# A change to a kernel

A Trainium2 kernel in raw Bass. Each change is traced through the code before it is run; then its result is given, and at the end why.

## The kernel

This version passes the check below. Parts that the changes do not touch are left out, as marked.

~~~python
from contextlib import ExitStack
import concourse.bass as bass
from concourse import mybir
F32 = mybir.dt.float32
F32R = mybir.dt.float32r
BF16 = mybir.dt.bfloat16
ALU = mybir.AluOpType
ACT = mybir.ActivationFunctionType
AX = mybir.AxisListType
ds = bass.ds
P = 128
HI, LO = 0, 1
PARTS = ((HI, HI), (LO, HI), (HI, LO))
# ... lines 14 to 16 left out
def run_steps(eng, step, total, period, first, ahead):
    loops = (total - first - ahead) // period
    for k in range(first):
        step(0, k)
    with eng.Fori(0, loops) as it:
        for k in range(first, first + period):
            step(it, k)
    for k in range(first, total - loops * period):
        step(loops, k)
def first_then_loop(eng, step, total):
    step(0)
    with eng.Fori(1, total) as i:
# ... lines 29 to 31 left out
def sandwich_kernel(nc, x_d, qkv1_d, wo1_d, qkvo2_d, ln_w_d, gate_d, moe_d, stack_d, out_d):
    B, TB, D = x_d.shape
# ... lines 34 to 40 stand in the diff
    E = gate_d.shape[2]
    EI = 176
    MG, _, MGC, _ = moe_d.shape
    TOPK = 4
    SCALE1 = float(DH1) ** -0.5
    SCALE2 = 192.0 ** -0.5
    WQKV2 = 3 * C * P
    QOFF = [0]
    for kj in range(TPB):
        QOFF.append(QOFF[-1] + TB - P * kj)
    POFF = [P * qi * (qi + 1) // 2 for qi in range(TPB + 1)]
    CAUSAL = QOFF[TPB]
    ctx = ExitStack()
    with ctx:
        def sb(stack, name, shape, dt=F32):
            return stack.enter_context(nc.sbuf_tensor(name, shape, dt))
        def sem(name):
            return ctx.enter_context(nc.semaphore(name))
        bank = [ctx.enter_context(nc.psum_tensor(f"bank{i}", [P, 512], F32)) for i in range(8)]
# ... lines 60 to 62 left out
        xT = sb(ctx, "xT", [P, 2, C, B * TB], F32R)
        ident = sb(ctx, "ident", [P, P])
        ident_b = sb(ctx, "ident_b", [P, P], BF16)
        mask_f = sb(ctx, "mask_f", [P, P])
        mask_b = sb(ctx, "mask_b", [P, P], BF16)
        ln_w = sb(ctx, "ln_w", [P, 2, C])
# ... lines 69 to 76 stand in the diff
        v1 = hs[:, :, :].rearrange("p t d -> p (t d)").rearrange("p (g k n) -> p g k n", g=G1, k=TPB)
        oT1 = acc[:, :, :].rearrange("p c t -> p (c t)").rearrange("p (g t) -> p g t", g=G1)
        q1_hl = xT[:, :, :, :].rearrange("p a c t -> p (a c t)").rearrange("p (g a t) -> p g a t", g=G1, a=2)
        with ExitStack() as l1:
            k1_hl = sb(l1, "k1_hl", [P, G1, 2, TB], F32R)
            v1_pad = sb(l1, "v1_pad", [P, TPB, GH, P])
            p1 = sb(l1, "p1", [P, 2, CAUSAL])
            pT1 = sb(l1, "pT1", [P, CAUSAL])
            stk = sb(l1, "stk", [P, 2, 2, TB], F32R)
            sel_raw = sb(l1, "sel_raw", [P, 16 * P])
# ... lines 87 to 102 stand in the diff
            stat2 = sb(l2, "stat2", [P, 3, 2, TPB])
        with ExitStack() as l3:
            xn2 = sb(l3, "xn2", [P, T, D])
            moe_hl = sb(l3, "moe_hl", [P, MGC, 2, 3 * C * P], F32R)
            sel_c = sb(l3, "sel_c", [64, MGC, P], F32R)
            sel_f = sb(l3, "sel_f", [64, MG, MGC, P])
# ... lines 109 to 116 left out
        x_in = [sem(f"x_in{b}") for b in range(B)]
        w1_in = sem("w1_in"); wo1_in = sem("wo1_in"); sel_in = sem("sel_in"); small_in = sem("small_in")
# ... lines 119 to 126 left out
        a1_exp = sem("a1_exp"); a1_rcp = sem("a1_rcp"); a1_norm = sem("a1_norm"); a1_t = sem("a1_t")
        a1_pta = sem("a1_pta"); a1_ptd = sem("a1_ptd"); a1_pv = sem("a1_pv"); a1_vpad = sem("a1_vpad")
        a1_zero = sem("a1_zero"); a1_o = sem("a1_o")
        m_y = sem("m_y"); m_ys = sem("m_ys"); m_u = sem("m_u"); m_nrm = sem("m_nrm"); m_x1 = sem("m_x1")
        m_hs = sem("m_hs"); m_xn = sem("m_xn"); m_tp = sem("m_tp"); m_hi = sem("m_hi"); m_lo = sem("m_lo")
        b_rawqkv = sem("b_rawqkv"); b_rawo = sem("b_rawo"); b_wqkv = sem("b_wqkv"); b_wo = sem("b_wo")
        b_qkv = sem("b_qkv"); b_hi = sem("b_hi"); b_lo = sem("b_lo"); b_s = sem("b_s"); b_max = sem("b_max")
        b_exp = sem("b_exp"); b_rcp = sem("b_rcp"); b_norm = sem("b_norm"); b_t = sem("b_t")
        b_pth = sem("b_pth"); b_ptl = sem("b_ptl"); b_pv = sem("b_pv"); b_oh = sem("b_oh"); b_ol = sem("b_ol")
        b_e = sem("b_e"); b_acc = sem("b_acc")
        r_tp = sem("r_tp"); r_hid = sem("r_hid"); r_xn = sem("r_xn"); r_tp2 = sem("r_tp2"); r_hi = sem("r_hi")
        r_lo = sem("r_lo"); r_lg = sem("r_lg"); r_sub = sem("r_sub"); r_exp = sem("r_exp"); r_w = sem("r_w")
        r_tp3 = sem("r_tp3"); r_wh = sem("r_wh"); r_wl = sem("r_wl"); r_gate = sem("r_gate")
        r_sel = sem("r_sel"); r_zero = sem("r_zero")
        e_raw = sem("e_raw"); e_split = sem("e_split"); e_g = sem("e_g"); e_w = sem("e_w"); e_u = sem("e_u")
        e_silu = sem("e_silu"); e_sw = sem("e_sw"); e_h = sem("e_h"); e_hh = sem("e_hh"); e_hlo = sem("e_hlo")
# ... lines 143 to 153 stand in the diff
                pool.sem_inc(pool_met, 1)
        def f32(ap):
            return ap.bitcast(F32)
# ... lines 157 to 162 stand in the diff
        u_out = xn2
        @block.sync
        def _(sp):
# ... lines 166 to 188 stand in the diff
                sp.wait_ge(e_split, g * MGC)
                sp.dma_start(raw_moe[:, :, :], moe_d[ds(g, 1)].rearrange("a p c n -> p (a c) n"))\
                    .then_inc(e_raw, 16)
            for b in range(B):
                sp.wait_ge(f_out, b + 1)
                sp.dma_start(out_d[b].rearrange("(j p) d -> p j d", p=P),
                             u_out[:, TPB * b:TPB * (b + 1), :]).then_inc(stored, 16)
            sp.wait_ge(stored, 16 * B)
        @block.gpsimd
        def _(pool):
# ... lines 199 to 216 left out
            def step1(it, k):
# ... lines 218 to 220 left out
                if not isinstance(n, int) or (n >= 2 and n + GH - 2 < N1):
                    pool_wait(pool, a1_pv, (n - 1) * TPB)
# ... lines 223 to 226 left out
            pool.memset(acc[:, :, :], 0.0).then_inc(b_acc0, 1)
            meet(pool, 2)
            def split2(raw, hl, count, done):
                pool.tensor_copy(hl[:, HI, :], raw[:, :]).then_inc(b_half, 1)
                pool_wait(pool, b_half, count)
                pool.tensor_tensor(hl[:, LO, :], raw[:, :], f32(hl[:, HI, :]), ALU.subtract).then_inc(done, 1)
            pool_wait(pool, b_rawqkv, 16)
            split2(raw_qkv, w2_hl, 1, b_wqkv)
# ... lines 235 to 255 stand in the diff
            pool.wait_ge(r_sel, 1)
            cnt = 1
            for half in range(2):
                part = sel_f[32 * half:32 * half + 32, :, :, :].rearrange("p g c n -> p (g c n)")
                width = MG * MGC * P
                for base, sign in ((0, 1), (EI - 1, -1)):
                    pool.affine_select(out=part, in_=part, compare_op=ALU.is_ge, fill=0.0, base=base,
                                       pattern=[[sign, width]], channel_multiplier=-sign * EI).then_inc(r_sel, 1)
# ... lines 264 to 277 stand in the diff
                n = it * PER3 + k
                static = isinstance(n, int)
                if not static or n < NE:
                    pool_wait(pool, e_hh, n + 1)
                    pool.tensor_tensor(h_hl[:, k % 2, LO, :], h_t[:, k % 2, :], f32(h_hl[:, k % 2, HI, :]),
                                       ALU.subtract).then_inc(e_hlo, 1)
                m = k - 2
                if 0 <= m < PER3 and m // MGC == B - 1 and (not static or it + 1 < MG):
# ... lines 286 to 292 stand in the diff
            roots = [0]
            def take_root():
# ... lines 295 to 299 left out
            act.activation(sel[:, :], sel_raw[:, :], ACT.Copy).then_inc(sel_ok, 1)
            act.wait_ge(gate_in, 16)
            act.activation(gate_hl[:, HI, :, :], gate_raw[:, :, :], ACT.Copy).then_inc(gate_ok, 1)
            def project(b):
                for c in range(C):
# ... lines 305 to 307 left out
                    act.activation(xT1[:, c, :], bank[c][:, :], ACT.Copy).then_inc(ph1_xT, 1)
# ... lines 309 to 313 left out
                for i in range(2):
                    act.wait_ge(ph1_mm, b * 6 + (5 + i))
                    for c in range(C):
                        ins = act.activation(
                            v1[:, b * 2 + c, 2 * i:2 * i + 2, :],
                            bank[6 + i][:, :].rearrange("p (j c n) -> p c j n", j=2, c=C)[:, c], ACT.Copy)
                    ins.then_inc(ph1_v, 1)
            first_then_loop(act, project, B)
            meet(act, 0)
# ... lines 323 to 329 stand in the diff
                if static and n == 0:
# ... lines 331 to 340 stand in the diff
                    kj = TPB - 1 - t
# ... lines 342 to 348 stand in the diff
                    exp(0)
                    exp(1)
                if values:
                    take_pt(1)
                if softmax:
# ... lines 354 to 357 left out
                if k % 2 == 0 and (not static or n // 2 + 1 < N1 // 2):
                    if not static or n >= 2:
                        act.wait_ge(a1_s, n * TPB)
# ... lines 361 to 371 left out
            for b in range(B):
                for c in range(C):
                    act.wait_ge(m_tp, b * C + c + 1)
                    act.activation(xT[:, HI, c, TB * b:TB * (b + 1)], bank[b * C + c][:, :], ACT.Copy,
# ... lines 376 to 424 stand in the diff
                    act.wait_ge(r_tp2, b * C + c + 1)
                    act.activation(xT[:, HI, c, TB * b:TB * (b + 1)], bank[b * C + c][:, :], ACT.Copy,
                                   scale=ln_w[:, 1, c:c + 1]).then_inc(r_hi, 1)
            act.wait_ge(r_sub, 1)
            act.activation(pr[:, :, :], lg[:, :, :], ACT.Exp).then_inc(r_exp, 1)
            act.wait_ge(r_zero, 1)
            for b in range(B):
# ... lines 432 to 440 stand in the diff
                act.activation(h_s[:, k % 2, :], bank[k % 2][:, :], ACT.Silu).then_inc(e_silu, 1)
                act.wait_ge(e_h, n + 1)
# ... lines 443 to 449 stand in the diff
            links = [0]
            def link(*instructions):
                for ins in instructions:
                    ins.then_inc(chain, 1)
# ... lines 454 to 486 left out
            def project(b):
                if later(b):
                    dve.wait_ge(ph1_tp, b * C)
                for j in range(TPB):
                    dve.tensor_scalar(xn1[:, j, :], x_sb[:, b * TPB + j, :], sm[:, 0, ds(b * TPB + j, 1)],
                                      sm[:, 1, ds(b * TPB + j, 1)], ALU.subtract, ALU.mult).then_inc(ph1_xn, 1)
                for m in range(4):
                    dst, scale = (q1_hl, SCALE1) if m < 2 else (k1_hl, 1.0)
# ... lines 495 to 500 left out
            def step1(it, k):
                n = it * GH + k
                static = isinstance(n, int)
# ... lines 504 to 518 stand in the diff
                    row_max(1)
                if values:
                    take_pt(0)
                if softmax:
# ... lines 523 to 526 left out
                if softmax:
                    dve.wait_ge(a1_exp, n * TPB + TPB)
                    dve.reciprocal(stat1[:, 2, k % 2, :], stat1[:, 1, k % 2, :]).then_inc(a1_rcp, 1)
                    dve.wait_ge(a1_rcp, n + 1)
                    for t in range(TPB):
                        qi = TPB - 1 - t
                        pt = p1[:, k % 2, POFF[qi]:POFF[qi + 1]]
                        dve.tensor_scalar(pt, pt, stat1[:, 2, k % 2, t:t + 1], None, ALU.mult)\
# ... lines 535 to 541 stand in the diff
                dve.wait_ge(m_ys, g + 1)
                link(*[dve.bn_stats(st6[:, i, :], y_sb[:, i, :]) for i in (2 * g, 2 * g + 1)])
            row_stats(LN_EPS)
            link(*[dve.tensor_scalar(u_sb[:, i, :], y_sb[:, i, :], mean[:, i:i + 1], rstd[:, i:i + 1],
                                     ALU.subtract, ALU.mult) for i in range(T)])
# ... lines 547 to 554 left out
            for i in range(T):
                dve.tensor_scalar(y_sb[:, i, :], hs[:, i, :], rstd[:, i:i + 1], None, ALU.mult).then_inc(m_xn, 1)
            dve.wait_ge(small_in, 16)
            for b in range(B):
                for c in range(C):
                    dve.wait_ge(m_hi, b * C + c + 1)
                    cols = slice(TB * b, TB * (b + 1))
                    dve.scalar_tensor_tensor(xT[:, LO, c, cols], bank[b * C + c][:, :], ln_w[:, 0, c:c + 1],
# ... lines 563 to 587 stand in the diff
                            dve.wait_ge(b_acc0, 1)
# ... lines 589 to 610 stand in the diff
                two = hs[:, 2 * g:2 * g + 2, :].rearrange("p j d -> p (j d)")
                dve.tensor_tensor(two, two, bank[g][:, :], ALU.add).then_inc(r_hid, 1)
# ... lines 613 to 615 left out
            for i in range(T):
                dve.tensor_scalar(xn2[:, i, :], hs[:, i, :], rstd[:, i:i + 1], None, ALU.mult).then_inc(r_xn, 1)
            for b in range(B):
                for c in range(C):
                    dve.wait_ge(r_hi, b * C + c + 1)
                    cols = slice(TB * b, TB * (b + 1))
                    dve.scalar_tensor_tensor(xT[:, LO, c, cols], bank[b * C + c][:, :], ln_w[:, 1, c:c + 1],
                                             f32(xT[:, HI, c, cols]), ALU.mult, ALU.subtract).then_inc(r_lo, 1)
# ... lines 624 to 691 left out
        def _(pe):
            def product(out, pairs, start=True, stop=True, **kw):
# ... lines 694 to 701 stand in the diff
            def project(b):
                pe.wait_ge(ph1_xn, b * TPB + TPB)
                if later(b):
                    pe.wait_ge(ph1_xT, b * C)
                for c in range(C):
                    for j in range(TPB):
                        ins = pe.transpose(bank[c][:, P * j:P * (j + 1)], xn1[:, j, P * c:P * (c + 1)], ident[:, :])
                    ins.then_inc(ph1_tp, 1)
# ... lines 710 to 717 left out
                for i in range(2):
                    for j in (0, 1):
                        rows = slice(P * (2 * i + j), P * (2 * i + j + 1))
                        ins = product(bank[6 + i][:, D * j:D * (j + 1)],
                                      [(xT1[:, c, rows], qkv1[:, c, 2 * D:3 * D]) for c in range(C)])
                    ins.then_inc(ph1_mm, 1)
            first_then_loop(pe, project, B)
            pe.wait_ge(sel_ok, 1)
# ... lines 726 to 732 stand in the diff
                n = it * GH + k
                static = isinstance(n, int)
                softmax, values = not static or n < N1, not static or n >= 1
                head, prev = k % GH, (k - 1) % GH
                if static and n == 0:
                    stack(0, 0)
                def scores(t):
                    qi = TPB - 1 - t
# ... lines 741 to 753 stand in the diff
                    if not static or n >= 2 or t >= 2:
# ... lines 755 to 761 stand in the diff
                def values_of(t):
                    kj = TPB - 1 - t
                    pe.wait_ge(a1_pta if t % 2 else a1_ptd, n * 2 + (t // 2 - 1))
                    if t == 0:
# ... lines 766 to 772 stand in the diff
                    scores(0)
                    scores(1)
                if values:
                    turn(0)
# ... lines 777 to 787 stand in the diff
                    values_of(2)
                    values_of(3)
                if k % 2 == 0 and (not static or n // 2 + 1 < N1 // 2):
                    pe.wait_ge(a1_stk, n + 2)
                    stack(it + (k + 2) // GH, (k // 2 + 1) % PAIRS1)
            run_steps(pe, step1, N1 + 1, GH, 2, 5)
            meet(pe, 1)
            pe.wait_ge(wo1_in, 16)
            for g in range(T // 2):
                for r in range(2):
                    b, j = divmod(2 * g + r, TPB)
                    ins = product(bank[g][:, D * r:D * (r + 1)],
                                  [(oT1[:, 2 * b + c, P * j:P * (j + 1)], wo1[:, c, :]) for c in range(C)])
                ins.then_inc(m_y, 1)
            def turn_all(src, ready, done):
                for b in range(B):
                    pe.wait_ge(ready, TPB * (b + 1))
                    for c in range(C):
                        for j in range(TPB):
                            ins = pe.transpose(bank[b * C + c][:, P * j:P * (j + 1)],
                                               src[:, TPB * b + j, P * c:P * (c + 1)], ident[:, :])
                        ins.then_inc(done, 1)
            def turn_acc(done):
                for g in range(T // 2):
                    for r in range(2):
                        for c in range(C):
                            i = 2 * g + r
                            ins = pe.transpose(bank[g][:, D * r + P * c:D * r + P * (c + 1)],
                                               acc[:, c, P * i:P * (i + 1)], ident[:, :])
                    ins.then_inc(done, 1)
            pe.wait_ge(m_ys, T // 2)
# ... lines 819 to 845 stand in the diff
                    kj = TPB - 1 - t
# ... lines 847 to 907 stand in the diff
            turn_all(xn2, r_xn, r_tp2)
            pe.wait_ge(r_lo, B * C)
            pe.wait_ge(gate_lo, 1)
            for i in range(T):
                ins = product(bank[0][:, E * i:E * (i + 1)],
                              [(xT[:, s, c, P * i:P * (i + 1)], gate_hl[:, m, c, :])
                               for c in range(C) for s, m in PARTS])
            ins.then_inc(r_lg, 1)
            pe.wait_ge(r_w, 2)
            for b in range(B):
                for j in range(TPB):
                    ins = pe.transpose(bank[1 + b][0:E + 2, P * j:P * (j + 1)], wtok[:, TPB * b + j, :], ident[:, :])
                ins.then_inc(r_tp3, 1)
# ... lines 921 to 953 left out
def kernel(**inputs):
# ... lines 955 to 958 left out
    D = x.shape[2]
    C = D // P
    def rows(w):
        w = np.asarray(w)
        return w.T.reshape(w.shape[1] // P, P, w.shape[0]).transpose(1, 0, 2)
    qkv1 = np.concatenate([rows(inputs[f"L0_attn_{n}"]) for n in ("Wq", "Wk", "Wv")], axis=2)
    wo1 = rows(inputs["L0_attn_Wo"])
    q_w, kv_w = rows(inputs["L0_ffn_q_w"]), rows(inputs["L0_ffn_kv_w"])
    H2 = 16
    q_w = q_w.reshape(P, C, H2, 192)[..., :P]
# ... lines 969 to 976 stand in the diff
    sh1, sh2 = np.asarray(inputs["L0_ffn_sh_gu_w"]), np.asarray(inputs["L0_ffn_sh_down_w"])
    EI, SI = w1.shape[1] // 2, sh2.shape[1]
    MG, MGC = 5, 5
    pad = np.zeros((MG * MGC * P - w1.shape[0] * EI - SI, D), w1.dtype)
    g_w = rows(np.concatenate([w1[:, :EI].reshape(-1, D), sh1[:SI], pad]))
    u_w = rows(np.concatenate([w1[:, EI:].reshape(-1, D), sh1[SI:], pad]))
# ... lines 983 to 986 left out
    for pair in range(4):
# ... lines 988 to 1002 left out
~~~

## The check

Each version is built for the chip and then run in the instruction-level simulator with its race detector on. The run must end, and the outputs must be finite and agree with the reference within bounds. A version can fail by a data race, a semaphore race, a deadlock, NaN or inf, wrong values, a read of memory that it has not written, or a refusal by the build. The simulator fills memory that was never written with NaN and refuses most reads of bytes that still belong to an earlier tile. The race detector takes semaphore waits and drains, with what follows from them, as order. Queue order serves between TensorE's matmuls and transposes, except in the row-tile case below; on another engine it does not order a compute instruction's write after an earlier compute instruction's read, whatever the distance. It also counts as data races, when nothing orders them, two engines on one PSUM bank and 32-partition quadrant, reads included; two matmuls from different row tiles of one tiling mode into one bank and quadrant; and two Pool instructions in which different Q7 cores both read or both write the same 16 partitions, the cores being counted from each operand's start partition. A wait on an engine's compute instruction covers its earlier compute instructions. Most reads of SBUF or PSUM bytes last written under another tensor's name are refused, padding included.

## Change 1, to the kernel above

~~~diff
--- before.py
+++ after.py
@@ -34,7 +34,7 @@
     C = D // P
     T = B * TB // P
     TPB = TB // P
-    H1, H2 = 16, qkvo2_d.shape[0]
+    H1, H2 = 16, 2 * qkvo2_d.shape[0]
     DH1 = D // H1
     GH = P // DH1
     G1 = B * H1 // GH
@@ -69,8 +69,8 @@
         gate_raw = sb(ctx, "gate_raw", [P, C, E])
         gate_hl = sb(ctx, "gate_hl", [P, 2, C, E], F32R)
         wo1 = sb(ctx, "wo1", [P, C, D])
-        raw_qkv = sb(ctx, "raw_qkv", [P, WQKV2])
-        raw_o = sb(ctx, "raw_o", [P, D])
+        raw_qkv = sb(ctx, "raw_qkv", [P, 2 * WQKV2])
+        raw_o = sb(ctx, "raw_o", [P, 2 * D])
         raw_moe = sb(ctx, "raw_moe", [P, MGC, 3 * C * P])
         st6 = sb(ctx, "st6", [P, T, 6])
         sm = sb(ctx, "sm", [P, 12, T])
@@ -87,16 +87,16 @@
             sel = sb(l1, "sel", [P, 16 * P], F32R)
             xn1 = sb(l1, "xn1", [P, TPB, D])
             xT1 = sb(l1, "xT1", [P, C, TB])
-            qkv1 = sb(l1, "qkv1", [P, C, 3 * D])
+            qkv1 = p1[:, :, :].rearrange("p a n -> p (a n)")[:, 0:C * 3 * D].rearrange("p (c n) -> p c n", c=C)
             stat1 = sb(l1, "stat1", [P, 3, 2, TPB])
         with ExitStack() as l12:
             y_sb = sb(l12, "y_sb", [P, T, D])
             u_sb = sb(l12, "u_sb", [P, T, D])
         with ExitStack() as l2:
-            w2_hl = sb(l2, "w2_hl", [P, 2, WQKV2], F32R)
-            wo2_hl = sb(l2, "wo2_hl", [P, 2, D], F32R)
+            w2_hl = sb(l2, "w2_hl", [P, 2, 2 * WQKV2], F32R)
+            wo2_hl = sb(l2, "wo2_hl", [P, 2, 2 * D], F32R)
             qk2 = sb(l2, "qk2", [P, 2, 2, TB], F32R)
-            v2 = sb(l2, "v2", [P, 2, 2, TB], F32R)
+            v2 = sb(l2, "v2", [P, 2, 2, TPB, 2 * P], F32R)
             p2 = sb(l2, "p2", [P, 2, CAUSAL])
             pT2 = sb(l2, "pT2", [P, 2, CAUSAL], F32R)
             o2 = sb(l2, "o2", [P, 2, TB], F32R)
@@ -143,11 +143,20 @@
         e_dn = sem("e_dn"); e_acc = sem("e_acc")
         f_tp = sem("f_tp"); f_y = sem("f_y"); f_u = sem("f_u"); f_nrm = sem("f_nrm"); f_out = sem("f_out")
         stored = sem("stored")
-        b_half = sem("b_half"); b_acc0 = sem("b_acc0"); e_half = sem("e_half"); gate_ok = sem("gate_ok"); gate_lo = sem("gate_lo"); gate_in = sem("gate_in")
+        b_half = sem("b_half"); b_acc0 = sem("b_acc0"); e_half = sem("e_half"); e_sel = sem("e_sel"); gate_ok = sem("gate_ok"); gate_lo = sem("gate_lo"); gate_in = sem("gate_in")
         fence = [sem(f"fence{i}") for i in range(4)]
         def meet(eng, i):
             eng.drain().then_inc(fence[i], 1)
             eng.wait_ge(fence[i], 5)
+        S1_BANK, S1_COL = (0, 1, 2, 2), (0, 0, 0, 2 * P)
+        PT1_BANK, STK_BANK, O1_BANK = (3, 4), (5, 6), 7
+        def s1(t):
+            return bank[S1_BANK[t]][:, S1_COL[t]:S1_COL[t] + P * (TPB - t)]
+        def s2(t):
+            return bank[t][:, 0:P * (TPB - t)]
+        def v2_half(k, part):
+            j = 2 - 2 * (k % 2)
+            return v2[:, k // 2 % 2, part, j:j + 2, :].rearrange("p j n -> p (j n)")
         def pool_wait(pool, sem_, value):
             pool.wait_ge(sem_, value)
             if not isinstance(value, int):
@@ -157,6 +166,7 @@
         block = ctx.enter_context(nc.Block())
         PAIRS1 = GH // 2
         N1 = G1 * GH
+        PER2 = 2 * B
         N2 = H2 * B
         PER3 = B * MGC
         NE = MG * PER3
@@ -166,23 +176,23 @@
             for b in range(B):
                 sp.dma_start(x_sb[:, TPB * b:TPB * (b + 1), :],
                              x_d[b].rearrange("(j p) d -> p j d", p=P)).then_inc(x_in[b], 16)
-            sp.dma_start(qkv1[:, :, :], qkv1_d).then_inc(w1_in, 16)
+            sp.dma_start(qkv1, qkv1_d).then_inc(w1_in, 16)
             sp.dma_start(sel_raw[:, :], stack_d).then_inc(sel_in, 16)
             sp.dma_start(wo1[:, :, :], wo1_d).then_inc(wo1_in, 16)
             sp.dma_start(ln_w[:, :, :], ln_w_d).then_inc(small_in, 16)
             sp.dma_start(gate_raw[:, :, :], gate_d).then_inc(gate_in, 16)
-            sp.dma_start(raw_qkv[:, :], qkvo2_d[0, :, 0:WQKV2]).then_inc(b_rawqkv, 16)
-            sp.dma_start(raw_o[:, :], qkvo2_d[0, :, WQKV2:]).then_inc(b_rawo, 16)
+            sp.dma_start(raw_qkv[:, :], qkvo2_d[0, :, 0:2 * WQKV2]).then_inc(b_rawqkv, 16)
+            sp.dma_start(raw_o[:, :], qkvo2_d[0, :, 2 * WQKV2:]).then_inc(b_rawo, 16)
             sp.dma_start(raw_moe[:, :, :], moe_d[0]).then_inc(e_raw, 16)
             meet(sp, 0)
             meet(sp, 1)
             meet(sp, 2)
-            with sp.Fori(1, H2) as h:
+            with sp.Fori(1, H2 // 2) as h:
                 sp.wait_ge(b_wqkv, h * 1)
-                sp.dma_start(raw_qkv[:, :], qkvo2_d[ds(h, 1), :, 0:WQKV2].rearrange("a p n -> p (a n)"))\
+                sp.dma_start(raw_qkv[:, :], qkvo2_d[ds(h, 1), :, 0:2 * WQKV2].rearrange("a p n -> p (a n)"))\
                     .then_inc(b_rawqkv, 16)
                 sp.wait_ge(b_wo, h * 1)
-                sp.dma_start(raw_o[:, :], qkvo2_d[ds(h, 1), :, WQKV2:].rearrange("a p n -> p (a n)"))\
+                sp.dma_start(raw_o[:, :], qkvo2_d[ds(h, 1), :, 2 * WQKV2:].rearrange("a p n -> p (a n)"))\
                     .then_inc(b_rawo, 16)
             meet(sp, 3)
             with sp.Fori(1, MG) as g:
@@ -235,21 +245,21 @@
             pool_wait(pool, b_rawo, 16)
             split2(raw_o, wo2_hl, 2, b_wo)
             def step2(it, k):
-                n = it * B + k
+                n = it * PER2 + k
                 static = isinstance(n, int)
-                if static and n >= N2:
+                if static and n >= N2 + 2:
                     return
-                if k % B == B - 1 and (not static or n + 1 < N2):
-                    head = it + (k + 1) // B
-                    pool_wait(pool, b_rawqkv, head * 16 + 16)
+                if k % PER2 == PER2 - 1 and (not static or n + 1 < N2):
+                    pair = it + (k + 1) // PER2
+                    pool_wait(pool, b_rawqkv, pair * 16 + 16)
                     pool_wait(pool, b_qkv, n * 3 + 3)
-                    split2(raw_qkv, w2_hl, head * 2 + 1, b_wqkv)
-                if k % B == 1 and (not static or n > B):
-                    head = it + k // B
-                    pool_wait(pool, b_rawo, head * 16 + 16)
+                    split2(raw_qkv, w2_hl, pair * 2 + 1, b_wqkv)
+                if k % PER2 == 1 and (not static or PER2 < n < N2):
+                    pair = it + k // PER2
+                    pool_wait(pool, b_rawo, pair * 16 + 16)
                     pool_wait(pool, b_e, (n - 1) * C)
-                    split2(raw_o, wo2_hl, head * 2 + 2, b_wo)
-            run_steps(pool, step2, N2, B, 2, 2)
+                    split2(raw_o, wo2_hl, pair * 2 + 2, b_wo)
+            run_steps(pool, step2, N2, PER2, 2, 2)
             meet(pool, 3)
             pool.memset(sel_f[:, :, :, :], 1.0).then_inc(r_sel, 1)
             pool.memset(f32(wT[:, :]), 0.0).then_inc(r_zero, 1)
@@ -264,14 +274,13 @@
                     cnt += 1
                     pool.wait_ge(r_sel, cnt)
             def split_moe(g, c, count):
-                pool.tensor_copy(sel_c[:, c, :], sel_f[:, g, c, :]).then_inc(e_half, 1)
-                pool.tensor_copy(moe_hl[:, c, HI, :], raw_moe[:, c, :]).then_inc(e_half, 1)
+                pool.tensor_copy(sel_c[:, c, :], sel_f[:, g, c, :]).then_inc(e_sel, 1)
                 pool_wait(pool, e_half, count)
                 pool.tensor_tensor(moe_hl[:, c, LO, :], raw_moe[:, c, :], f32(moe_hl[:, c, HI, :]),
                                    ALU.subtract).then_inc(e_split, 1)
             pool_wait(pool, e_raw, 16)
             for c in range(MGC):
-                split_moe(0, c, 2 * c + 2)
+                split_moe(0, c, c + 1)
             pool.wait_ge(r_tp, T // 2)
             pool.memset(acc[:, :, :], 0.0).then_inc(r_zero, 1)
             def step3(it, k):
@@ -286,7 +295,7 @@
                     c = m % MGC
                     pool_wait(pool, e_raw, it * 16 + 32)
                     pool_wait(pool, e_dn, (n - 1) * C)
-                    split_moe(it + 1, c, it * (2 * MGC) + (2 * MGC + 2 * c + 2))
+                    split_moe(it + 1, c, it * MGC + (MGC + c + 1))
             run_steps(pool, step3, NE + 2, PER3, 2, 4)
         @block.scalar
         def _(act):
@@ -323,7 +332,7 @@
             def take_stack(m_par, count):
                 for w in range(2):
                     act.wait_ge(a1_sel, count + w + 1)
-                    act.activation(stk[:, m_par, w, :], bank[4 + w][:, :], ACT.Copy).then_inc(a1_stk, 1)
+                    act.activation(stk[:, m_par, w, :], bank[STK_BANK[w]][:, :], ACT.Copy).then_inc(a1_stk, 1)
             def step1(it, k):
                 n = it * GH + k
                 static = isinstance(n, int)
@@ -331,10 +340,10 @@
                     take_stack(0, 0)
                 def exp(t):
                     qi = TPB - 1 - t
-                    act.wait_ge(a1_max, n * TPB + (t + 1))
+                    act.wait_ge(a1_max, n * TPB + (t + 1 if t < 2 else TPB))
                     if t == 0 and (not static or n >= 2):
                         act.wait_ge(a1_t, (n - 1) * TPB)
-                    act.activation(p1[:, k % 2, POFF[qi]:POFF[qi + 1]], bank[t % 2][:, 0:P * (qi + 1)], ACT.Exp,
+                    act.activation(p1[:, k % 2, POFF[qi]:POFF[qi + 1]], s1(t), ACT.Exp,
                                    bias=stat1[:, 0, k % 2, t:t + 1],
                                    accum_out=stat1[:, 1, k % 2, t:t + 1]).then_inc(a1_exp, 1)
                 def take_pt(t):
@@ -342,7 +351,7 @@
                     act.wait_ge(a1_t, n * TPB + (t + 1 - TPB))
                     if not static or n >= 2:
                         act.wait_ge(a1_pv, n * TPB + (t + 1 - 2 * TPB))
-                    act.activation(pT1[:, QOFF[kj]:QOFF[kj + 1]], bank[2 + t % 2][:, 0:TB - P * kj], ACT.Copy)\
+                    act.activation(pT1[:, QOFF[kj]:QOFF[kj + 1]], bank[PT1_BANK[t % 2]][:, 0:TB - P * kj], ACT.Copy)\
                        .then_inc(a1_pta, 1)
                 softmax, values = not static or n < N1, not static or n >= 1
                 if softmax:
@@ -376,49 +385,51 @@
                                    scale=ln_w[:, 0, c:c + 1]).then_inc(m_hi, 1)
             meet(act, 2)
             def step2(it, k):
-                n = it * B + k
+                n = it * PER2 + k
                 static = isinstance(n, int)
-                par = (k - 1) % 2
-                if not static or n < N2:
+                here, prev = not static or n < N2, not static or 1 <= n <= N2
+                if here:
                     for i in range(3):
                         act.wait_ge(b_qkv, n * 3 + (i + 1))
                         if i == 0 and (not static or n >= 1):
                             act.wait_ge(b_s, n * TPB)
-                        if i == 2 and (not static or n >= 2):
-                            act.wait_ge(b_pv, (n - 1) * TPB)
-                        dst = v2[:, k % 2, HI, :] if i == 2 else qk2[:, i, HI, :]
+                        if i == 2 and k % 2 == 0 and (not static or n >= 4):
+                            act.wait_ge(b_pv, (n - 2) * TPB)
+                        dst = v2_half(k, HI) if i == 2 else qk2[:, i, HI, :]
                         act.activation(dst, bank[4 + i][:, :], ACT.Copy, scale=(SCALE2 if i == 0 else 1.0))\
                            .then_inc(b_hi, 1)
-                for t in range(TPB):
-                    if not static or 1 <= n <= N2:
+                if prev:
+                    for t in range(TPB):
                         kj = TPB - 1 - t
                         act.wait_ge(b_t, n * TPB + (t + 1 - TPB))
                         if not static or n >= 2:
                             act.wait_ge(b_pv, n * TPB + (t + 1 - 2 * TPB))
-                        act.activation(pT2[:, HI, QOFF[kj]:QOFF[kj + 1]], bank[2 + t % 2][:, 0:TB - P * kj],
+                        act.activation(pT2[:, HI, QOFF[kj]:QOFF[kj + 1]], bank[t][:, 0:TB - P * kj],
                                        ACT.Copy).then_inc(b_pth, 1)
-                if not static or n < N2:
+                if here:
                     for t in range(TPB):
                         qi = TPB - 1 - t
                         act.wait_ge(b_max, n * TPB + (t + 1))
                         if t == 0 and (not static or n >= 2):
                             act.wait_ge(b_t, (n - 1) * TPB)
-                        act.activation(p2[:, k % 2, POFF[qi]:POFF[qi + 1]], bank[t % 2][:, 0:P * (qi + 1)],
+                        act.activation(p2[:, k % 2, POFF[qi]:POFF[qi + 1]], s2(t),
                                        ACT.Exp, bias=stat2[:, 0, k % 2, t:t + 1],
                                        accum_out=stat2[:, 1, k % 2, t:t + 1]).then_inc(b_exp, 1)
-                if not static or n < N2:
                     act.wait_ge(b_rcp, n + 1)
                     for t in range(TPB):
                         qi = TPB - 1 - t
                         pt = p2[:, k % 2, POFF[qi]:POFF[qi + 1]]
                         act.activation(pt, pt, ACT.Copy, scale=stat2[:, 2, k % 2, t:t + 1]).then_inc(b_norm, 1)
-                if not static or 1 <= n <= N2:
+                if prev:
                     act.wait_ge(b_pv, n * TPB)
                     if not static or n >= 2:
                         act.wait_ge(b_e, (n - 1) * C)
                     act.activation(o2[:, HI, :], bank[7][:, :], ACT.Copy).then_inc(b_oh, 1)
-            run_steps(act, step2, N2 + 2, B, 2, 4)
+            run_steps(act, step2, N2 + 2, PER2, 4, 4)
             meet(act, 3)
+            act.wait_ge(e_raw, 16)
+            for c in range(MGC):
+                act.activation(moe_hl[:, c, HI, :], raw_moe[:, c, :], ACT.Copy).then_inc(e_half, 1)
             take_root()
             for b in range(B):
                 for c in range(C):
@@ -432,9 +443,16 @@
                 act.wait_ge(r_tp3, b + 1)
                 act.activation(wT[0:E + 2, TB * b:TB * (b + 1)], bank[1 + b][0:E + 2, :], ACT.Copy)\
                    .then_inc(r_wh, 1)
+            def moe_hi(c):
+                act.activation(moe_hl[:, c, HI, :], raw_moe[:, c, :], ACT.Copy).then_inc(e_half, 1)
             def step3(it, k):
                 n = it * PER3 + k
                 static = isinstance(n, int)
+                m = k - 2
+                if 0 <= m < PER3 and m // MGC == B - 1 and (not static or it + 1 < MG):
+                    act.wait_ge(e_raw, it * 16 + 32)
+                    act.wait_ge(e_dn, (n - 1) * C)
+                    moe_hi(m % MGC)
                 if static and n >= NE:
                     return
                 act.wait_ge(e_g, n + 1)
@@ -443,7 +461,7 @@
                 if not static or n >= 2:
                     act.wait_ge(e_dn, (n - 1) * C)
                 act.activation(h_hl[:, k % 2, HI, :], h_t[:, k % 2, :], ACT.Copy).then_inc(e_hh, 1)
-            run_steps(act, step3, NE, PER3, 2, 2)
+            run_steps(act, step3, NE, PER3, 2, 3)
             take_root()
         @block.vector
         def _(dve):
@@ -504,15 +522,15 @@
                 softmax, values = not static or n < N1, not static or n >= 1
                 def row_max(t):
                     qi = TPB - 1 - t
-                    dve.wait_ge(a1_s, n * TPB + (t + 1))
-                    dve.tensor_reduce(stat1[:, 0, k % 2, t:t + 1], bank[t % 2][:, 0:P * (qi + 1)], AX.X, ALU.max,
+                    dve.wait_ge(a1_s, n * TPB + (t + 1 if t < 2 else TPB))
+                    dve.tensor_reduce(stat1[:, 0, k % 2, t:t + 1], s1(t), AX.X, ALU.max,
                                       negate=True).then_inc(a1_max, 1)
                 def take_pt(t):
                     kj = TPB - 1 - t
                     dve.wait_ge(a1_t, n * TPB + (t + 1 - TPB))
                     if not static or n >= 2:
                         dve.wait_ge(a1_pv, n * TPB + (t + 1 - 2 * TPB))
-                    dve.tensor_copy(pT1[:, QOFF[kj]:QOFF[kj + 1]], bank[2 + t % 2][:, 0:TB - P * kj])\
+                    dve.tensor_copy(pT1[:, QOFF[kj]:QOFF[kj + 1]], bank[PT1_BANK[t % 2]][:, 0:TB - P * kj])\
                        .then_inc(a1_ptd, 1)
                 if softmax:
                     row_max(0)
@@ -535,7 +553,7 @@
                            .then_inc(a1_norm, 1)
                 if k % GH == 0 and (not static or n >= 1):
                     dve.wait_ge(a1_pv, n * TPB)
-                    dve.tensor_copy(oT1[:, it + (k // GH - 1), :], bank[6][:, :]).then_inc(a1_o, 1)
+                    dve.tensor_copy(oT1[:, it + (k // GH - 1), :], bank[O1_BANK][:, :]).then_inc(a1_o, 1)
             run_steps(dve, step1, N1 + 1, GH, 2, 5)
             meet(dve, 1)
             for g in range(T // 2):
@@ -563,25 +581,28 @@
                                              f32(xT[:, HI, c, cols]), ALU.mult, ALU.subtract).then_inc(m_lo, 1)
             meet(dve, 2)
             def step2(it, k):
-                n = it * B + k
+                n = it * PER2 + k
                 static = isinstance(n, int)
-                values = not static or 1 <= n <= N2
-                def take_pt(t):
-                    kj = TPB - 1 - t
-                    dve.wait_ge(b_pth, n * TPB + (t + 1 - TPB))
-                    dve.tensor_tensor(pT2[:, LO, QOFF[kj]:QOFF[kj + 1]], bank[2 + t % 2][:, 0:TB - P * kj],
-                                      f32(pT2[:, HI, QOFF[kj]:QOFF[kj + 1]]), ALU.subtract).then_inc(b_ptl, 1)
-                if not static or n < N2:
+                here, prev = not static or n < N2, not static or 1 <= n <= N2
+                if here:
                     for i in range(3):
                         dve.wait_ge(b_hi, n * 3 + (i + 1))
-                        dst = v2[:, k % 2] if i == 2 else qk2[:, i]
-                        dve.scalar_tensor_tensor(dst[:, LO, :], bank[4 + i][:, :], SCALE2 if i == 0 else 1.0,
-                                                 f32(dst[:, HI, :]), ALU.mult, ALU.subtract).then_inc(b_lo, 1)
-                if values:
-                    take_pt(0)
-                    take_pt(1)
+                        hi, lo = (v2_half(k, HI), v2_half(k, LO)) if i == 2 else (qk2[:, i, HI, :], qk2[:, i, LO, :])
+                        dve.scalar_tensor_tensor(lo, bank[4 + i][:, :], SCALE2 if i == 0 else 1.0,
+                                                 f32(hi), ALU.mult, ALU.subtract).then_inc(b_lo, 1)
+                if prev:
+                    for t in range(TPB):
+                        kj = TPB - 1 - t
+                        dve.wait_ge(b_pth, n * TPB + (t + 1 - TPB))
+                        dve.tensor_tensor(pT2[:, LO, QOFF[kj]:QOFF[kj + 1]], bank[t][:, 0:TB - P * kj],
+                                          f32(pT2[:, HI, QOFF[kj]:QOFF[kj + 1]]), ALU.subtract).then_inc(b_ptl, 1)
+                if here:
+                    for t in range(TPB):
+                        dve.wait_ge(b_s, n * TPB + (t + 1))
+                        dve.tensor_reduce(stat2[:, 0, k % 2, t:t + 1], s2(t), AX.X,
+                                          ALU.max, negate=True).then_inc(b_max, 1)
                 if not static or n >= 2:
-                    b = (k - 2) % B
+                    b = (k - 2) // 2 % B
                     for c in range(C):
                         dve.wait_ge(b_e, n * C + (c + 1 - 2 * C))
                         if static and n == 2 and c == 0:
@@ -589,22 +610,14 @@
                         cols = slice(TB * b, TB * (b + 1))
                         dve.tensor_tensor(acc[:, c, cols], acc[:, c, cols], bank[4 + c][:, :], ALU.add)\
                            .then_inc(b_acc, 1)
-                if values:
-                    take_pt(2)
-                    take_pt(3)
-                if not static or n < N2:
-                    for t in range(TPB):
-                        qi = TPB - 1 - t
-                        dve.wait_ge(b_s, n * TPB + (t + 1))
-                        dve.tensor_reduce(stat2[:, 0, k % 2, t:t + 1], bank[t % 2][:, 0:P * (qi + 1)], AX.X,
-                                          ALU.max, negate=True).then_inc(b_max, 1)
+                if here:
                     dve.wait_ge(b_exp, n * TPB + TPB)
                     dve.reciprocal(stat2[:, 2, k % 2, :], stat2[:, 1, k % 2, :]).then_inc(b_rcp, 1)
-                if values:
+                if prev:
                     dve.wait_ge(b_oh, n * 1)
                     dve.tensor_tensor(o2[:, LO, :], bank[7][:, :], f32(o2[:, HI, :]), ALU.subtract)\
                        .then_inc(b_ol, 1)
-            run_steps(dve, step2, N2 + 2, B, 3, 4)
+            run_steps(dve, step2, N2 + 2, PER2, 4, 4)
             meet(dve, 3)
             for g in range(T // 2):
                 dve.wait_ge(r_tp, g + 1)
@@ -694,8 +707,8 @@
                 for i, (a, b) in enumerate(pairs):
                     ins = pe.matmul(out, a, b, start=start and i == 0, stop=stop and i == len(pairs) - 1, **kw)
                 return ins
-            def mask_diagonal(t, qi):
-                pe.matmul(bank[t % 2][:, P * qi:P * (qi + 1)], ident_b[:, :], mask_b[:, :], start=True, stop=False,
+            def mask_diagonal(scores, qi):
+                pe.matmul(scores[:, P * qi:P * (qi + 1)], ident_b[:, :], mask_b[:, :], start=True, stop=False,
                           skip_group_check=True)
             pe.wait_ge(const, 6)
             pe.wait_ge(w1_in, 16)
@@ -726,7 +739,7 @@
             meet(pe, 0)
             def stack(g, pair):
                 for w, src in enumerate((q1_hl, k1_hl)):
-                    product(bank[4 + w][:, :],
+                    product(bank[STK_BANK[w]][:, :],
                             [(sel[:, P * (4 * pair + 2 * w + a):P * (4 * pair + 2 * w + a + 1)], src[:, g, a, :])
                              for a in (HI, LO)]).then_inc(a1_sel, 1)
             def step1(it, k):
@@ -741,13 +754,12 @@
                     rows = slice(64 * (k % 2), 64 * (k % 2) + 64)
                     if t == 0:
                         pe.wait_ge(a1_stk, n + (2 - k % 2))
-                    if not static or n * TPB + t >= 2:
-                        pe.wait_ge(a1_exp, n * TPB + (t - 1))
+                    if not static or n >= 1:
+                        pe.wait_ge(a1_exp, n * TPB + (t + 1 if t < 2 else TPB) - TPB)
                     m = (k // 2) % 2
-                    mask_diagonal(t, qi)
-                    pe.matmul(bank[t % 2][:, 0:P * (qi + 1)], stk[rows, m, 0, P * qi:P * (qi + 1)],
-                              stk[rows, m, 1, 0:P * (qi + 1)], start=False, stop=True, skip_group_check=True)\
-                        .then_inc(a1_s, 1)
+                    mask_diagonal(s1(t), qi)
+                    pe.matmul(s1(t), stk[rows, m, 0, P * qi:P * (qi + 1)], stk[rows, m, 1, 0:P * (qi + 1)],
+                              start=False, stop=True, skip_group_check=True).then_inc(a1_s, 1)
                 def turn(t):
                     kj = TPB - 1 - t
                     pe.wait_ge(a1_norm, n * TPB + (t + 1 - TPB))
@@ -755,7 +767,7 @@
                         taken = a1_pta if t % 2 else a1_ptd
                         pe.wait_ge(taken, n * 2 + (t // 2 - 2))
                     for qi in range(kj, TPB):
-                        ins = pe.transpose(bank[2 + t % 2][:, P * (qi - kj):P * (qi - kj + 1)],
+                        ins = pe.transpose(bank[PT1_BANK[t % 2]][:, P * (qi - kj):P * (qi - kj + 1)],
                                            p1[:, (k - 1) % 2, POFF[qi] + P * kj:POFF[qi] + P * (kj + 1)],
                                            ident[:, :])
                     ins.then_inc(a1_t, 1)
@@ -766,7 +778,7 @@
                         pe.wait_ge(a1_vpad, n * 1)
                         if prev == 0 and (not static or n > GH):
                             pe.wait_ge(a1_o, it + (k - 1) // GH)
-                    pe.matmul(bank[6][:, P * kj:TB], v1_pad[:, kj, prev, :], pT1[:, QOFF[kj]:QOFF[kj + 1]],
+                    pe.matmul(bank[O1_BANK][:, P * kj:TB], v1_pad[:, kj, prev, :], pT1[:, QOFF[kj]:QOFF[kj + 1]],
                               start=(prev == 0 and t == 0), stop=(prev == GH - 1 and t == TPB - 1),
                               skip_group_check=True).then_inc(a1_pv, 1)
                 if softmax:
@@ -777,11 +789,9 @@
                     turn(1)
                 if softmax:
                     scores(2)
+                    scores(3)
                 if values:
                     values_of(0)
-                if softmax:
-                    scores(3)
-                if values:
                     turn(2)
                     values_of(1)
                     turn(3)
@@ -819,27 +829,25 @@
             turn_all(y_sb, m_xn, m_tp)
             meet(pe, 2)
             def step2(it, k):
-                n = it * B + k
+                n = it * PER2 + k
                 static = isinstance(n, int)
                 here = not static or n < N2
                 prev = not static or 1 <= n <= N2
-                b = k % B
+                b, head = k // 2 % B, k % 2
                 def turn(t):
                     kj = TPB - 1 - t
                     pe.wait_ge(b_norm, n * TPB + (t + 1 - TPB))
-                    if not static or n >= 2 or t >= 2:
-                        pe.wait_ge(b_ptl, n * TPB + (t - 1 - TPB))
                     for qi in range(kj, TPB):
-                        ins = pe.transpose(bank[2 + t % 2][:, P * (qi - kj):P * (qi - kj + 1)],
+                        ins = pe.transpose(bank[t][:, P * (qi - kj):P * (qi - kj + 1)],
                                            p2[:, (k - 1) % 2, POFF[qi] + P * kj:POFF[qi] + P * (kj + 1)],
                                            ident[:, :])
                     ins.then_inc(b_t, 1)
                 def scores(t):
                     qi = TPB - 1 - t
-                    if not static or n * TPB + t >= 2:
-                        pe.wait_ge(b_exp, n * TPB + (t - 1))
-                    mask_diagonal(t, qi)
-                    product(bank[t % 2][:, 0:P * (qi + 1)],
+                    if prev:
+                        pe.wait_ge(b_ptl, n * TPB + (t + 1 - TPB))
+                    mask_diagonal(s2(t), qi)
+                    product(s2(t),
                             [(qk2[:, 0, s, P * qi:P * (qi + 1)], qk2[:, 1, m, 0:P * (qi + 1)]) for s, m in PARTS],
                             start=False, skip_group_check=True).then_inc(b_s, 1)
                 def values_of(t):
@@ -847,61 +855,55 @@
                     pe.wait_ge(b_ptl, n * TPB + (t + 1 - TPB))
                     if t == 0 and (not static or n >= 2):
                         pe.wait_ge(b_ol, n - 1)
+                    if t == 2 and k % 2 == 1 and here:
+                        pe.wait_ge(b_lo, n * 3 + 3)
+                    own = slice(P * ((k - 1) % 2), P * ((k - 1) % 2 + 1))
                     product(bank[7][:, P * kj:TB],
-                            [(v2[:, (k - 1) % 2, s, P * kj:P * (kj + 1)], pT2[:, m, QOFF[kj]:QOFF[kj + 1]])
+                            [(v2[:, (k - 1) // 2 % 2, s, kj, own], pT2[:, m, QOFF[kj]:QOFF[kj + 1]])
                              for s, m in PARTS], start=(t == 0), stop=(t == TPB - 1), skip_group_check=True)\
                         .then_inc(b_pv, 1)
                 if here:
-                    if b == 0:
-                        pe.wait_ge(b_wqkv, it + (k // B + 1))
+                    if b == 0 and head == 0:
+                        pe.wait_ge(b_wqkv, it + (k // PER2 + 1))
                     for i in range(2):
                         if not static or n >= 1:
                             pe.wait_ge(b_lo, n * 3 + (i - 2))
                         if not static or n >= 3:
                             pe.wait_ge(b_acc, n * C + (i + 1 - 3 * C))
                         product(bank[4 + i][:, :],
-                                [(w2_hl[:, s, P * (C * i + c):P * (C * i + c + 1)], xT[:, m, c, TB * b:TB * (b + 1)])
+                                [(w2_hl[:, s, P * (C * (2 * i + head) + c):P * (C * (2 * i + head) + c + 1)],
+                                  xT[:, m, c, TB * b:TB * (b + 1)])
                                  for c in range(C) for s, m in PARTS]).then_inc(b_qkv, 1)
                     if not static or n >= 1:
                         pe.wait_ge(b_lo, n * 3)
-                    for j in range(TPB):
-                        rows = slice(TB * b + P * j, TB * b + P * (j + 1))
-                        ins = product(bank[6][:, P * j:P * (j + 1)],
-                                      [(xT[:, s, c, rows], w2_hl[:, m, P * (2 * C + c):P * (2 * C + c + 1)])
+                    for j in (0, 1):
+                        first = TB * b + P * (2 - 2 * head + j)
+                        ins = product(bank[6][:, 2 * P * j:2 * P * (j + 1)],
+                                      [(xT[:, s, c, first:first + P],
+                                        w2_hl[:, m, P * (4 * C + 2 * c):P * (4 * C + 2 * c + 2)])
                                        for c in range(C) for s, m in PARTS])
                     ins.then_inc(b_qkv, 1)
                 if prev:
-                    turn(0)
-                    turn(1)
+                    for t in range(TPB):
+                        turn(t)
                 if not static or n >= 2:
-                    if b == 2:
-                        pe.wait_ge(b_wo, it + ((k - 2) // B + 1))
+                    if k % PER2 == 2:
+                        pe.wait_ge(b_wo, it + ((k - 2) // PER2 + 1))
                     pe.wait_ge(b_ol, n - 1)
                     for c in range(C):
                         pe.wait_ge(b_lo, n * 3 + (c + 1) if here else N2 * 3)
                         if not static or n >= 3:
                             pe.wait_ge(b_acc, n * C + (c + 1 - 3 * C))
-                        product(bank[4 + c][:, :], [(wo2_hl[:, s, P * c:P * (c + 1)], o2[:, m, :]) for s, m in PARTS])\
-                            .then_inc(b_e, 1)
-                if prev:
-                    turn(2)
-                    turn(3)
+                        product(bank[4 + c][:, :], [(wo2_hl[:, s, D * head + P * c:D * head + P * (c + 1)], o2[:, m, :])
+                                                    for s, m in PARTS]).then_inc(b_e, 1)
                 if here:
                     pe.wait_ge(b_lo, n * 3 + 2)
-                    scores(0)
-                    scores(1)
+                    for t in range(TPB):
+                        scores(t)
                 if prev:
-                    values_of(0)
-                    values_of(1)
-                if here:
-                    scores(2)
-                if prev:
-                    values_of(2)
-                if here:
-                    scores(3)
-                if prev:
-                    values_of(3)
-            run_steps(pe, step2, N2 + 2, B, 3, 4)
+                    for t in range(TPB):
+                        values_of(t)
+            run_steps(pe, step2, N2 + 2, PER2, 4, 4)
             meet(pe, 3)
             turn_acc(r_tp)
             pe.wait_ge(r_hid, T // 2)
@@ -969,8 +971,10 @@
     k_w = kv_w[..., :H2 * P].reshape(P, C, H2, P)
     v_w = kv_w[..., H2 * P:2 * H2 * P].reshape(P, C, H2, P)
     o_w = rows(inputs["L0_ffn_o_w"]).transpose(1, 0, 2)
-    heads = [a.transpose(2, 0, 1, 3).reshape(H2, P, C * P) for a in (q_w, k_w, v_w)]
-    qkvo2 = np.concatenate(heads + [o_w], axis=2)
+    q_w, k_w, v_w = (a.reshape(P, C, H2 // 2, 2, P) for a in (q_w, k_w, v_w))
+    parts = [a.transpose(2, 0, 3, 1, 4) for a in (q_w, k_w)] + [v_w.transpose(2, 0, 1, 3, 4),
+                                                                o_w.reshape(H2 // 2, 2, P, D).transpose(0, 2, 1, 3)]
+    qkvo2 = np.concatenate([a.reshape(H2 // 2, P, -1) for a in parts], axis=2)
     ln_w = np.stack([np.asarray(inputs[f"L0_ffn_ln{i}_w"]).reshape(C, P).T for i in (1, 2)], axis=1)
     gate = rows(inputs["L0_ffn_gate_w"])
     w1, w2 = np.asarray(inputs["L0_ffn_w1"]), np.asarray(inputs["L0_ffn_w2"])
~~~

### Trace

1. Hunks in order.
 - H2 becomes 2 × the rows of `qkvo2_d`; `raw_qkv` and `raw_o` double.
 - `qkv1` becomes a view of `p1`; `w2_hl`, `wo2_hl` and `v2` grow.
 - New `e_sel`, bank tables, `s1`, `s2`, `v2_half`, `PER2`.
 - SP and Pool step2 work on head pairs. The HI half of `moe_hl` moves from Pool to ACT.
 - step1: scores in banks 0, 1, 2, 2; transposes in 3, 4; stacks in 5, 6; output in 7.
 - step2: banks 0 to 3 hold transposes, then scores; V of two heads comes half a batch at a time.
 - The host packs the pair layout.

2. Sizes. `bank[b*C+c]`, T//2 groups of banks and `2 * b + c` in `oT1` fit B=4, C=2, D=256, TB=512, TPB=4. Then GH=8, N1=64, CAUSAL=1280, N2=64, PER2=8, PER3=20, NE=100.

3. Space. The l1 phase loses 6144 B (`qkv1`) and gains 3072+1024 B, so it shrinks by 2048 B. The l2 tensors come to 12288+4096+8192+16384+10240+10240+4096+96 = 65632 B. The l1 ones come to 32768+16384+10240+5120+8192+8192+8192+4096+4096+96 = 97376 B, so l2 stays far below l1. The l3 phase gains 4096 B; its full total has omitted lines, and its printed tensors are near 62 KB. No overflow is visible.

4. Does `qkv1` survive inside `p1`? It takes 2·768=1536 of 2560 elements. PE reads it only in `project` after `w1_in`, under the same tensor. The first `exp` write to `p1` follows `meet(act, 0)`, which drains all five engines.

5. Packing. Q and K columns are (head·C+c)·P, K shifted by 2CP; PE reads `P * (C * (2 * i + head) + c)`. V starts at 4CP with order c, head, n; PE reads 256 columns from `P * (4 * C + 2 * c)`. O columns are head·D+…, matching `D * head + P * c`. The row width is 1536+512, which agrees with the two DMA slices.

6. step1, bank 2. `scores(2)` fills columns 0:256 and `scores(3)` fills 256:384. Does the second mask's `start=True` harm t=2? The Trainium skill's PSUM page says it clears bits, not data; t=2 has already finished its accumulation in PE order. Each mask sets only its own 128 columns, so the following score matmul adds there and overwrites elsewhere.

7. Collisions on bank 2. `row_max(2)` waits a1_s for 4n+4, after `scores(3)`. `exp(2)` waits a1_max for 4n+4, after `row_max(3)`. The next `scores(2)` waits a1_exp for all of the previous step. For t<2 the wait is (n-1)·4+t+1, exactly the exp that read that bank. Consecutive steps use different 64-row tiles, but writes into one bank are separated by those exp waits; within a step the score matmuls share one row tile.

8. Deadlock in step1? The interleaving of later `row_max`/`take_pt` and `exp`/`take_pt` is left out. PE issues `scores(3)` before `values_of(0)`, needing only prior-step exps, so `row_max(2)` can always be met. `turn(2)` and `turn(3)` need, beside the previous step's norms, only t=0 and t=1 copies, which precede those waits, and neither side of `row_max(3)` needs ACT's later copies. No cycle appears in either plausible interleaving.

9. step2 trip ranges. PE, ACT and DVE: loops=(66-8)//8=7, n=0..3 static, 4..59 looped, 60..65 tail. Dynamic trips satisfy n≥4 and n<64. Pool: loops=60//8=7, looped n=2..57, tail 58..63. QKV splits fall at n=7,15,…,55 and output splits at n=9,…,57, pairs 1 to 7 each. The b_half counts run 3,4,5,6… in issue order.

10. Weight reuse. At n=7 Pool waits b_qkv 24, all of pair 0; PE at n=8 waits b_wqkv 2. At n=9 Pool waits b_e 16, covering heads' products for indices 0..7; PE at n=10 (k=10) waits b_wo 0+1+1=2. At n=58, b_wo 8. SP overwrites the raw buffers after b_wqkv/b_wo h, which follow both halves' reads.

11. `v2`. Even k computes token blocks 2, 3 and odd k blocks 0, 1; `v2_half` gives 2:4 and 0:2. At n=1, `values_of(0)` and `(1)` read blocks 3, 2 made at n=0 (b_lo≥3 already met); t=2 waits b_lo 6 for block 1 of n=1. For n=64, index 63 is complete, with b_lo 192 waited.
 Is the slot overwritten early? At n=4 ACT waits b_pv 8: values through step 2, indices 0 and 1, the slot's former users. Odd steps inherit that wait; DVE's LO follows b_hi.

12. Banks 0..3 in step2. `turn(t)` at n waits b_norm (n-1)·4+t+1; norms follow b_rcp, which follows all four exps, and those follow the row maxima. `scores(t)` waits b_ptl (n-1)·4+t+1, after ACT's HI read and DVE's LO read. The removed b_ptl wait in `turn` is replaced by the preceding step's scores wait.

13. `acc` is now updated for the same batch in consecutive steps. Is the second read-modify-write ordered? DVE at n+1 waits b_e, and PE's product there waited b_acc (n-2)·C+c+1, precisely the step n addition for c. At n=3 that is 1 and 2. It is ordered. The batch index `(k - 2) // 2 % B` gives 3 at n=65, as needed.

14. Order of step2 for a cycle. PE's output product at n needs b_ol n-1 and b_acc from n-1, both from DVE's preceding step. DVE's later placement of `acc` waits on scores(n), which PE issues after the product. Scores need b_ptl, issued by DVE before row maxima. ACT's pT2 copies need, beside this step's transposes, values of n-1 only. No loop forms.

15. MoE halves. ACT's first five copies wait e_raw 16; Pool waits e_half 1..5. In the loop k=17..21, n-2 is the final batch for chunk c, and both engines wait e_dn (n-1)·C. Pool waits 6..10 for it=0. ACT loops 95//20=4 times, giving groups 1..4; the tail is excluded by `it + 1 < MG`. The next `raw_moe` DMA waits e_split, which implies ACT's reads.
 `e_sel` has no waiter; `sel_c` is covered by the later e_split of the same engine under the stated check. PE's expert loop is left out. ACT's earlier e_dn wait concerns element n-2, whose ACT and Pool work is already issued; the verdict does not assume a hidden dependency.

16. New operands: V moving width is 256, output two 256-column halves of bank 6; ACT copies write float32r SBUF, as elsewhere. PSUM is not touched by Pool. These are legal.

17. No fault was found. The riskiest access is `values_of(2)` reading a half of `v2` made in the same step, closed by `pe.wait_ge(b_lo, n * 3 + 3)`. Next is the shared bank 2, closed by the TPB-valued waits. The forecast is a pass, with residual risk in the omitted PE expert loop.

Verdict before the run: it passes the check (chance of passing: 85 in 100).

### Result

The version passed the check.

## Why change 1 passed

A near version failed with a data race:

~~~text
PsumBankConflict: PSUM bank conflict (core 0): Activation READ(bank2) and the earlier DVE READ(bank2) both use PSUM bank 2, partitions 0-31, and nothing orders them: the earlier instruction is DVE instruction #66 and engine Activation is only synchronized with DVE instructions through #65.
Prior Instruction I-2621 : DVE TensorReduce wait:S[a1_s]>=4 out=[dt.float32@stat1_set+3:[[24, 128], [1, 1]]] in=[dt.float32@bank2_set+256:[[512, 128], [1, 128]]] op=AluOpType.max axis=AxisListType.X negate=True  update:S[a1_max]++1
[cut]
~~~

From that version to this one:

~~~diff
--- before.py
+++ after.py
@@ -341,5 +341,5 @@
                 def exp(t):
                     qi = TPB - 1 - t
-                    act.wait_ge(a1_max, n * TPB + (t + 1))
+                    act.wait_ge(a1_max, n * TPB + (t + 1 if t < 2 else TPB))
                     if t == 0 and (not static or n >= 2):
                         act.wait_ge(a1_t, (n - 1) * TPB)
~~~

The easiest place to break is PSUM bank 2 in `step1`, where `S1_BANK, S1_COL = (0, 1, 2, 2), (0, 0, 0, 2 * P)` puts scores 2 and 3 in one bank. Two facts must hold there: ACT may not read score 2 while DVE still reads score 3, and DVE may not read score 2 while TensorE still writes score 3.

The first is kept by `act.wait_ge(a1_max, n * TPB + (t + 1 if t < 2 else TPB))`: `exp(2)` waits for 4n+4, so `row_max(3)` is complete. The near version waited for 4n+3, which covers only `row_max(2)`.

Its message matches. I-2621 is a DVE `TensorReduce` on `bank2_set+256`, 128 columns, waiting `a1_s` >= 4 and writing `stat1_set+3`: that is `row_max(3)` at n=0. ACT was ordered only through DVE #65, one instruction short. The Activation read is likely `exp(2)`; the message does not print its operands.

The rule is in the message and on the Trainium skill's PSUM page: two engines on one bank and 32-partition quadrant conflict, reads against reads and disjoint columns included. TensorE is held off by `dve.wait_ge(a1_s, n * TPB + (t + 1 if t < 2 else TPB))` and, for the next step, by the `a1_exp` wait for 4n in `scores`. No run shows either of those weakened.

On a chip. No chip run of this version is shown, and a pass in the simulator leaves that open.

The trace in hindsight. The forecast was right. Step 7 decided it: "`exp(2)` waits a1_max for 4n+4, after `row_max(3)`" is exactly the order whose loss the near version shows. 

B=4 in step 2 is inferred from shapes and bank use, since the input shapes are not printed. Step 8 rested on left-out lines for the interleaving of `row_max`, `take_pt` and `exp`, and step 15 left the PE expert loop unseen. The pass settles both doubts for the checker: no deadlock in `step1`, and no race, never-written read or wrong value from moving the HI half of `moe_hl` to ACT or from the unwaited `e_sel`. The space total in step 3, also partly hidden, is settled too.

To carry over. When two score blocks are packed into one PSUM bank at disjoint columns, check that every engine change on that bank waits for the last access to either block, reads against reads included, and not only for the block about to be read.
